# A change to a kernel

A Trainium2 kernel in Tile. Each change is traced through the code before it is run; then its result is given, and at the end why.

## The inputs

From the reference program:

~~~python
kernel_name = 'mk_xattn_seq_d4_seqx_r4_0c78a6'
~~~

The reference program's inputs, by name, type and shape:

~~~text
x: float32 [8, 256, 512]
ctx_2048: float32 [8, 256, 512]
mask_BxS2_bf1: bool [8, 256]
mask_Bx1xSxS2_ff0: float32 [8, 1, 256, 256]
L0_xattn_ln1_w: float32 [512]
L0_xattn_ln1_b: float32 [512]
L0_xattn_q_w: float32 [512, 512]
L0_xattn_q_b: float32 [512]
L0_xattn_k_w: float32 [512, 512]
L0_xattn_k_b: float32 [512]
L0_xattn_v_w: float32 [512, 512]
L0_xattn_v_b: float32 [512]
L0_xattn_cproj_w: float32 [512, 512]
L0_xattn_cproj_b: float32 [512]
L0_xattn_ln2_w: float32 [512]
L0_xattn_ln2_b: float32 [512]
L0_xattn_fc_w: float32 [512, 2048]
L0_xattn_fc_b: float32 [2048]
L0_xattn_proj_w: float32 [2048, 512]
L0_xattn_proj_b: float32 [512]
L1_xattn_w_q: float32 [512, 512]
L1_xattn_w_k: float32 [512, 512]
L1_xattn_w_v: float32 [512, 512]
L1_xattn_w_o: float32 [512, 512]
L1_xattn_alpha: float32 []
L2_xattn_Wq: float32 [512, 512]
L2_xattn_bq: float32 [512]
L2_xattn_Wk: float32 [512, 128]
L2_xattn_bk: float32 [128]
L2_xattn_Wv: float32 [512, 128]
L2_xattn_bv: float32 [128]
L2_xattn_Wo: float32 [512, 512]
L2_xattn_bo: float32 [512]
L2_xattn_gamma: float32 [512]
L2_xattn_beta: float32 [512]
L3_xattn_Wq: float32 [512, 512]
L3_xattn_Wk: float32 [512, 512]
L3_xattn_Wv: float32 [512, 512]
L3_xattn_Wo: float32 [512, 512]
L3_xattn_ln_gamma: float32 [512]
L3_xattn_ln_beta: float32 [512]
L3_xattn_gate: float32 [1]
~~~

## The kernel

This version passes the check below. Parts that the changes do not touch are left out, as marked.

~~~python
from contextlib import ExitStack
import concourse.bass as bass
import concourse.tile as tile
from concourse import mybir
from concourse.masks import make_identity
from concourse._compat import with_exitstack
F = mybir.dt.float32
R = mybir.dt.float32r
U8 = mybir.dt.uint8
AF = mybir.ActivationFunctionType
ALU = mybir.AluOpType
AX = mybir.AxisListType
PSUM = bass.MemoryType.PSUM
STAGE = 4
P = 128
D = 512
PASSES = ((0, 0), (0, 1), (1, 0))
MMUS = 1.0 / 2400.0
B0, B0E = 6.2, 9.0
B2, B3 = 9.0, 5.5
LEAD = 5
N3, NFA = 0, 5
PRIO = 100
BURST = 4000
EL2 = 18.0
GA, GC = 0.044715, 0.7978845608028654
COLS = [
# ... lines 28 to 30 left out
COFF = {}
# ... lines 32 to 35 left out
NCOL = _o
ROWS = ["cproj_b", "proj_b", "bo2", "g2", "b2", "bv2r"]
WORDS = dict(a=2048, b=1024, c=512, v=1536)
def S(s):
    o = []
    for p in s.split(","):
        k, r = p[0], p[1:].split("-")
        o += [f"{k}{i}" for i in range(int(r[0]), int(r[-1]) + 1)]
    return o
SMALL = dict(sm1=8, st6=4, negm=3, mhl3=3, mhl=2, mx=2, mT=3)
C0_SB = dict(wk="a0-1", wv="a6-7", wq="a8-9", xs="a2-5", x8="a10-11", stg="b0-2", nat="b3-6", vo="b7-8,v0",
             h="b9-10", xt="c0-3", bc="c4-5", m="c6-8")
A0_SB = dict(stack="a12-15", wc="a0-1", w8="a2-5", x8="a10-11", at="a6-7", stg="b3,b4,b6",
             P="b5,b0-2", V="v1,v0", vo="b7", nat="b8,b9", h="b10", hc="c0-3", xt="c4-7", bc="c8")
FA_SB = dict(fw="a8-9", pw="a2-3", gs="a4-5", ys="a10-11", stg="b3,b4,b6", hl="c0-3", hr="b7-8", xt="c0-3", x32="c4-7", bc="b9")
FF_SB = dict(fw="a12-13,a8-9", pw="a14-15,a2-3", gs="a0-1,a4-5", ys="a10-11", stg="b3,b4,v1,b1", hl="b10,b5",
             hr="b6,v0,b7,b8", xt="c0-1,c4-7", bc="c8")
L_SB = dict(wq="a12-13", wo="a0-1", ws="a8-9,a2", x8="a4", cx="a5,a3", ec="a6", pk="a7", at="a10-11", stack="a14-15",
            ks="b0,b1", P="b2,b6,b7", nat="b3,b4", h="b5,b10,b9,b8", nd="c0-1", V4="c4", xt="c2", p1="c8",
            bc="c5-7", V="c3", va="v0", vb="v1")
L3_SB = dict(L_SB, wk="a8-9", wv="a2,a6", x8="a4-5", st5="a3", vo="b3,b4", V="v0-1",
             xt="c2", x32="c8")
ALLP = list(range(8))
PH_PS = dict(pp=[0, 1, 2], sm=[3, 4], st=[5, 6], av=[7])
@with_exitstack
def tile_xattn_stack(
# ... lines 62 to 84 left out
    w2v: bass.AP,
    w2o: bass.AP,
    w3qT: bass.AP,
    w3kT: bass.AP,
# ... lines 89 to 91 left out
):
    nc = tc.nc
    NTOK = x.shape[0]
    NB = NTOK // 256
    NG = NB // 2
    ctx.enter_context(nc.allow_non_contiguous_dma(reason="small strided loads"))
    const = ctx.enter_context(tc.tile_pool(name="const", bufs=1))
    pool = ctx.enter_context(tc.tile_pool(name="slots", bufs=1, reuse_waits="tile"))
    banks = ctx.enter_context(tc.tile_pool(name="banks", bufs=1, space=PSUM, reuse_waits="tile"))
    uid = [0]
    used = {}
    def nm(s):
        uid[0] += 1
        return f"{s}_{uid[0]}"
    class Phase:
        def __init__(self, sb, ps):
            self.sb = {k: S(v) for k, v in sb.items()}
            self.ps = ps
        def _next(self, ring):
            k = tuple(ring)
            used[k] = used.get(k, -1) + 1
            return ring[used[k] % len(ring)]
        def T(self, shape, dt, tag):
            shape = list(shape)
            if tag in SMALL:
                return pool.tile(shape, dt, tag=tag, bufs=SMALL[tag], name=nm(tag))
            s = self._next(self.sb[tag])
            words = WORDS[s[0]]
            t = pool.tile([P, words], dt, tag=s, bufs=1, name=nm(tag))
            n = 1
            for d in shape[1:]:
                n *= d
            assert n <= words, (tag, s, shape)
            t = t[: shape[0], :n]
            if len(shape) > 2:
                names = [f"d{i}" for i in range(1, len(shape))]
                t = t.rearrange(
                    f"p ({' '.join(names)}) -> p {' '.join(names)}", **{k: d for k, d in zip(names[1:], shape[2:])}
                )
            return t
        def T8(self, tag="x8"):
            t = self.T([P, 2, 2, 2, 256], R, tag)
            return [t[:, 0], t[:, 1]]
        def PS(self, tag):
            b = self._next(self.ps[tag])
            return banks.tile([P, D], F, tag=f"bank{b}", bufs=1, name=nm(tag))
    def dram(shape, name):
        return tc.dram_tile(shape, F, name=nm(name))
    def fp(ap):
        return ap.bitcast(F)
    ident = const.tile([P, P], F, name="ident")
    make_identity(nc, ident)
    mhalf = const.tile([P, 4], F, name="mhalf")
    nc.gpsimd.memset(mhalf, -0.5)
    def split(stg, w, scale=None, lo=None):
        lo = lo or nc.gpsimd
        if scale is None:
            nc.scalar.copy(w[:, 0], stg)
            lo.tensor_tensor(w[:, 1], stg, fp(w[:, 0]), ALU.subtract)
        else:
            nc.scalar.activation(w[:, 0], stg, AF.Copy, scale=scale)
            nc.vector.scalar_tensor_tensor(w[:, 1], stg, scale, fp(w[:, 0]), ALU.mult, ALU.subtract)
    def load_w(ph, src, tag, scale=None, lo=None, stag="stg"):
        ws = []
        v = src.rearrange("(i k p) n -> i p k n", k=2, p=P)
        n = src.shape[1]
        for i in range(v.shape[0]):
            stg = ph.T([P, 2, n], F, stag)
            nc.sync.dma_start(out=stg, in_=v[i])
            w = ph.T([P, 2, 2, n], R, tag)
            split(stg, w, scale, lo)
            ws.append(w)
        return ws
    def load_hl(ph, drs, tag):
        ws = []
        for d in drs:
            w = ph.T([P, 2, 2, D], R, tag)
            nc.sync.dma_start(out=fp(w), in_=d)
            ws.append(w)
        return ws
    def sel(ws, j, kc):
        return ws[kc // 2][:, j, kc % 2, :]
    def feat_steps(pt, ws, ft, xs, n):
        k = 0
        for kc in range(4):
            for wj, xj in PASSES:
                nc.tensor.matmul(
                    pt[:, :n],
                    lhsT=sel(ws, wj, kc)[:, ft * P : (ft + 1) * P],
                    rhs=sel(xs, xj, kc),
                    start=(k == 0),
# ... lines 183 to 185 left out
                yield
    def tok_steps(pt, xs, tt, ws, n):
        k = 0
        for kc in range(4):
            for xj, wj in PASSES:
                nc.tensor.matmul(
                    pt[:, :n],
                    lhsT=sel(xs, xj, kc)[:, tt * P : (tt + 1) * P],
                    rhs=sel(ws, wj, kc),
                    start=(k == 0),
                    stop=(k == 11),
                )
                k += 1
                yield
    def feat_mm(pt, ws, ft, xs, n=D):
        run(feat_steps(pt, ws, ft, xs, n))
        return 12 * n * MMUS
    def tok_mm(pt, xs, tt, ws, n=D):
        run(tok_steps(pt, xs, tt, ws, n))
        return 12 * n * MMUS
    def feat_g(pt, ws, ft, xs, n=D):
        yield from halves(feat_steps(pt, ws, ft, xs, n), 6 * n * MMUS)
    def tok_g(pt, xs, tt, ws, n=D):
        yield from halves(tok_steps(pt, xs, tt, ws, n), 6 * n * MMUS)
    def halves(gen, us):
        for k, _ in enumerate(gen):
            if k == 5:
                yield Open(us)
    def run(gen):
        while True:
            try:
                next(gen)
            except StopIteration as e:
                return e.value
# ... lines 220 to 236 left out
        def __init__(self):
            self.q = []
            self.now = 0.0
            self.acc = 0.0
            self.step = 0
            self.even = False
            self.open = None
            self.ran = []
        def add(self, gen, hot=False):
            e = [gen, 0.0]
            if hot:
                self.q.insert(sum(1 for x in self.q if x[2]), e + [True])
            else:
                self.q.append(e + [False])
            return gen
        def tick(self, us, budget):
            self.now += us
            self.acc = min(self.acc + budget, 8.0)
            self.ran = []
            while self.acc > 0.0 and self.one():
                pass
        def one(self):
            if self.open:
                self.adv(self.open)
                return True
            for again in (False, True):
                for e in self.q:
                    if e[1] <= self.now and (not self.even or again and self.acc > 1.4 or e not in self.ran):
                        self.ran.append(e)
                        self.adv(e)
                        return True
            return False
        def adv(self, e):
            try:
                c = next(e[0])
            except StopIteration:
                self.q.remove(e)
                return
            self.open = e if isinstance(c, Open) else None
            if c < 0.0:
                e[1] = self.now - c
            else:
                self.now += c
                self.acc -= c
        def until(self, cond):
            n = 0
            while not cond():
                self.adv(self.open or self.q[n % len(self.q)])
                n += 1
                assert n < 9000
            if self.even:
                self.acc = 0.0
        def drain(self):
            while self.q:
                self.ran = []
                if not self.one():
                    self.now = min(e[1] for e in self.q)
    fill = Fillers()
    def layer_norm_tiles(ph, tiles, eps):
# ... lines 296 to 301 left out
        rs = ph.T([P, n], F, "sm1")
        nc.gpsimd.tensor_scalar(rs, mv[:, :, 1], eps, None, ALU.add)
        nc.gpsimd.tensor_tensor(rs, rs, mhalf[:, 0:n], ALU.pow)
        for i, t in enumerate(tiles):
            nc.vector.tensor_scalar(t, t, mv[:, i, 0:1], rs[:, i : i + 1], ALU.subtract, ALU.mult)
        return tiles
    def to_feat(*a, **k):
        return run(to_feat_g(*a, **k))
    def to_feat_g(ph, tiles, w=None, b=None, tag="x8"):
        n = len(tiles)
        N = n * P
        m = 4 // n
        xs = ph.T8(tag) if n == 2 else [ph.T([P, 2, 2, N], R, tag) for _ in range(2)]
        for k0 in range(0, 4, m):
# ... lines 316 to 327 left out
            else:
# ... lines 329 to 331 left out
                nc.scalar.copy(hi, x32)
                nc.gpsimd.tensor_tensor(lo, x32, fp(hi), ALU.subtract)
            if k0 + m < 4:
                yield TR
        return xs
    def feat_out(ph, b, xs, wq, qd, biases):
        g, bb = divmod(b, 2)
        for f2 in range(2):
# ... lines 340 to 344 left out
            c += feat_mm(pt[:, 256:512], wq, 2 * f2 + 1, xs, n=256)
            nat = ph.T([P, 2, 2, 256], R, "nat")
            p3 = pt.rearrange("p (i t) -> p i t", i=2)
            if biases is None:
                nc.scalar.copy(nat[:, :, 0, :], p3)
                nc.vector.tensor_tensor(nat[:, :, 1, :], p3, fp(nat[:, :, 0, :]), ALU.subtract)
            else:
                for i in range(2):
                    hi, lo = nat[:, i, 0, :], nat[:, i, 1, :]
                    bias = biases[:, 2 * f2 + i : 2 * f2 + i + 1]
                    nc.scalar.activation(hi, p3[:, i], AF.Identity, bias=bias)
                    nc.vector.scalar_tensor_tensor(lo, p3[:, i], bias, fp(hi), ALU.add, ALU.subtract)
            if qd is q2d:
                d6 = q2d[b][f2].rearrange("i (s r) h t -> s (r h) i t", s=3)
                for s, j in enumerate((0, 1, 0)):
                    nc.sync.dma_start(out=d6[s], in_=fp(nat[:, :, j]))
            else:
                for i in range(2):
                    nc.sync.dma_start(out=qd[g][2 * f2 + i][bb].rearrange("j p t -> p j t"), in_=fp(nat[:, i]))
            yield c
    class Pair(list):
        def free(self):
            free_h.append(self.slot)
    def load_pair(ph, src, tag="h"):
        if ph.sb[tag][0][0] == "b":
            t = ph.T([P, 2, D], F, tag)
            nc.sync.dma_start(out=t, in_=src)
            return [t[:, 0], t[:, 1]]
        ts = []
        for i in range(2):
            t = ph.T([P, D], F, tag)
            nc.sync.dma_start(out=t, in_=src[:, i])
            ts.append(t)
        return ts
    class Lazy:
        def __init__(self, ph):
            self.ph, self.t = ph, None
        def __getitem__(self, i):
            if self.t is None:
                self.t = self.ph.T8("at")
            return self.t[i]
    free_h = []
    def take_pair(ph, src):
        s = free_h.pop(0)
        t = pool.tile([P, WORDS[s[0]]], F, tag=s, bufs=1, name=nm("h"))[:, : 2 * D].rearrange("p (i d) -> p i d", i=2)
        nc.sync.dma_start(out=t, in_=src)
        r = Pair([t[:, 0], t[:, 1]])
        r.slot = s
        return r
    def nat_d(name):
        return [[dram([2, 2, P, 256], name) for _ in range(4)] for _ in range(NG)]
    xp = x.rearrange("(b i p) d -> b p i d", i=2, p=P)
    cp_ = ctxn.rearrange("(b i p) d -> b p i d", i=2, p=P)
    outp = out.rearrange("(b i p) d -> b p i d", i=2, p=P)
    hd = [dram([P, 2, D], "hd") for _ in range(NB)]
    h1d = [dram([P, 2, D], "h1d") for _ in range(NB)]
    h2d = [dram([P, 2, D], "h2d") for _ in range(NB)]
    k0d, q0d, k3d, q3d = (nat_d(n) for n in ("k0d", "q0d", "k3d", "q3d"))
    v0d = [dram([P, 2, 768], "v0d") for _ in range(NB)]
    v3d = [dram([P, 2, 768], "v3d") for _ in range(NB)]
    q2d = [[dram([2, 96, 4, 256], "q2d") for _ in range(2)] for _ in range(NB)]
    k2d = [dram([96, 4, 2, 256], "k2d") for _ in range(4)]
    avd = [[dram([P, D], "avd") for _ in range(4)] for _ in range(NB)]
    med = [dram([P, 2, 2, D], "med") for _ in range(2)]
    wkvd = dram([P, 2, 2, D], "wkvd")
    mnd = [dram([P, 2, 2, D], "mnd") for _ in range(2)]
    ph1 = Phase(C0_SB, dict(pp=ALLP))
    def load_ctx(ph, g):
        xs = []
        v = ctxT[:, g * D : (g + 1) * D].rearrange("(i k p) n -> i p k n", k=2, p=P)
        for i in range(2):
            stg = ph.T([P, 2, D], F, "stg")
            nc.sync.dma_start(out=stg, in_=v[i])
            t = ph.T([P, 2, 2, D], R, "xs")
            split(stg, t, None, nc.vector)
            xs.append(t)
        return xs
# ... lines 422 to 425 left out
    for i in range(2):
        for src, o, tag in ((wkv, sws, "nat"), (ctv, sxs, "stg")):
            o.append(ph1.T([P, 2, D], F, tag))
            nc.sync.dma_start(out=o[i], in_=src[i])
# ... lines 430 to 435 left out
    colst = const.tile([P, NCOL], F, name="colst")
    nc.sync.dma_start(out=colst, in_=cols_in)
    scal = const.tile([P, 2], F, name="scal")
# ... lines 439 to 445 left out
    anyv = const.tile([NB, 1], F, name="anyv")
    nc.vector.tensor_reduce(anyv, mrow, AX.X, ALU.max)
    anyv_d = dram([NB, 1], "anyv_d")
    nc.sync.dma_start(out=anyv_d, in_=anyv)
    anyb = const.tile([P, NB], F, name="anyb")
    nc.sync.dma_start(out=anyb, in_=anyv_d.rearrange("b o -> o b").to_broadcast([P, NB]))
    mrow_d = dram([NB, 256], "mrow_d")
    nc.sync.dma_start(out=mrow_d, in_=mrow)
    mb0_d = dram([NB, 256], "mb0_d")
    nc.sync.dma_start(out=mb0_d, in_=fp(mb0))
    def cols(name):
        o, n = COFF[name]
        return colst[:, o : o + n]
    def col(name, i):
        return cols(name)[:, i : i + 1]
    def bcrow(ph, name):
        t = ph.T([P, D], F, "bc")
        i = ROWS.index(name)
        nc.sync.dma_start(out=t, in_=rows_in[i : i + 1, :].to_broadcast([P, D]))
        return t
    SC32 = 1.0 / 32.0**0.5
    qbs = const.tile([P, 4], F, name="qbs")
    nc.vector.tensor_scalar(qbs, cols("qb0"), SC32, None, ALU.mult)
    def values(ph, xs, tts, wv, vd):
        for kt in range(2):
            pt = ph.PS("pp")
            c = tok_mm(pt, xs, tts + kt, wv)
            V = ph.T([P, 8, 3, 32], F, "vo")
            nc.gpsimd.memset(V[:, :, 1, :], 1.0)
            nc.scalar.copy(V[:, :, 0:3:2, :], pt.rearrange("p (v x d) -> p v x d", x=2, d=32))
            nc.sync.dma_start(out=vd[:, kt], in_=V.rearrange("p v x d -> p (v x d)"))
            yield c
    TR = 8 * 2 * P * MMUS
    class Features:
        def __init__(self, ph, src, w, bias, tag):
            self.__dict__.update(ph=ph, w=w, bias=bias)
            self.hs = load_pair(ph, src, tag)
        def make(self):
            layer_norm_tiles(self.ph, self.hs, 1e-5)
            return to_feat(self.ph, self.hs, self.w, self.bias)
    def kv0(g, xs):
# ... lines 487 to 490 left out
        for ft in range(4):
# ... lines 492 to 494 left out
            nc.vector.scalar_tensor_tensor(k32, pt, col("kb0", ft), mbc, ALU.add, ALU.mult)
            nat = ph1.T([P, 2, 2, 256], R, "nat")
            k3 = k32.rearrange("p (b t) -> p b t", b=2)
            nc.scalar.copy(nat[:, :, 0, :], k3)
            nc.gpsimd.tensor_tensor(nat[:, :, 1, :], k3, fp(nat[:, :, 0, :]), ALU.subtract)
            nc.sync.dma_start(
                out=k0d[g][ft].rearrange("b j p t -> p (b j) t"), in_=fp(nat.rearrange("p b j t -> p (b j) t"))
            )
            yield c
        for bb in range(2):
            yield from values(ph1, xs, 2 * bb, wv, v0d[2 * g + bb])
    wv = load_w(ph1, wv0, "wv")
    wv_lo = [i for i in nc.cur_bb.bb.instructions if i.engine == mybir.EngineType.Pool][-1]
    run(kv0(0, xs0))
    wq = load_w(ph1, wq0, "wq", scale=SC32)
    fs = [Features(ph1, xp[b], "l1w", "l1b", "h") for b in range(2)]
    xs1 = load_ctx(ph1, 1)
# ... lines 512 to 517 left out
        def __init__(self, ts):
            self.ts = ts
            self.i = -1
        def next(self):
            self.i += 1
            return self.ts[self.i % len(self.ts)]
    def flat(t):
        return fp(t).rearrange("p h t -> p (h t)")
    class Burst:
        def __enter__(self):
            self.prev = None
            return self
        def __call__(self, o, lhsT, rhs, start, stop):
            def mm():
                self.prev = nc.tensor.matmul(
                    o, lhsT=lhsT, rhs=rhs, start=start, stop=stop, skip_group_check=True
                ).ins
            if self.prev is None:
                mm()
            else:
                with tc.issue_after(self.prev), tc.high_priority(BURST):
                    mm()
        def __exit__(self, *a):
            return False
    class Mha:
        NCH = 4
        US = 0.6
        ELAG = 2.0
        def __init__(self, ph, st, b, ft, qd, kd, vbias):
            self.__dict__.update(ph=ph, st=st, b=b, ft=ft, vbias=vbias)
            g, bb = divmod(b, 2)
            self.qv = qd[g][ft][bb].rearrange("j (d h) t -> (j d) (h t)", h=4)
            self.kv = kd[g][ft][bb].rearrange("j (d h) t -> (j d) (h t)", h=4)
        def load(self):
            b = self.b
            self.qs, self.ks = self.st.next(), self.st.next()
            qf, kf = flat(self.qs), flat(self.ks)
            nc.sync.dma_start(out=kf[0:32], in_=self.kv[0:32])
            nc.sync.dma_start(out=kf[32:96], in_=self.kv)
            nc.sync.dma_start(out=qf[0:64], in_=self.qv)
            nc.sync.dma_start(out=qf[64:96], in_=self.qv[0:32])
            nc.sync.dma_start(
                out=fp(self.ks)[96:97], in_=mb0_d[b : b + 1, :].unsqueeze(1).to_broadcast([1, 4, 256])
            )
        def A(self, h):
# ... lines 563 to 577 left out
            if h == 3:
                m = self.mhl = ph.T([P, 2, 8], R, "mhl3")
                nc.gpsimd.tensor_copy(m[:, 0], self.negm)
                nc.gpsimd.tensor_tensor(m[:, 1], self.negm, fp(m[:, 0]), ALU.subtract)
        def B(self):
            ph = self.ph
            mp = ph.PS("pp")
            nc.tensor.transpose(mp[0:16, 0:P], fp(self.mhl.rearrange("p j c -> p (j c)")), ident)
            mT = ph.T([32, P], R, "mT")[0:16]
            nc.scalar.copy(mT, mp[0:16, 0:P])
            nc.sync.dma_start(out=flat(self.qs)[97:99], in_=fp(mT))
# ... lines 589 to 610 left out
        def AV(self, kt):
            av, ft = self.av, self.ft
            with Burst() as mm:
                for h in (2, 3, 0, 1):
                    v = 192 * ft + 96 * (h // 2) + 64 * (h % 2)
                    mm(av[32 * h : 32 * h + 32, 0:256], self.V[:, kt, v : v + 32], self.ps[kt][:, h], kt == 0, False)
                for h in (2, 3, 0, 1):
                    v = 192 * ft + 32
                    mm(av[32 * h : 32 * h + 32, 256:512], self.V[:, kt, v : v + 32], self.ps[kt][:, h], False, kt == 1)
        def D(self):
# ... lines 621 to 631 left out
            if self.vbias is None:
                nc.scalar.copy(hi, o)
                nc.gpsimd.tensor_tensor(lo, o, fp(hi), ALU.subtract)
            else:
                bias = col(self.vbias, ft)
                nc.scalar.activation(hi, o, AF.Identity, bias=bias)
                nc.vector.scalar_tensor_tensor(lo, o, bias, fp(hi), ALU.add, ALU.subtract)
        def E(self):
            pass
    def pipeline(units, before, after, budget, ordered=lambda t: False):
# ... lines 642 to 644 left out
        def keep_order(first):
            for x in nc.cur_bb.bb.instructions[first:]:
                if x.engine == mybir.EngineType.PE:
                    if prev[0] is not None:
                        tc.add_manual_dep(
                            x,
                            prev[0].name,
                            mybir.DependencyInfo(mybir.DependencyClass.NoSync, mybir.DependencyReason.DATA),
                            reason="keep_order",
                        )
                    prev[0] = x
        def finish(e):
            units[e].D()
            late.append((fill.now + units[e].ELAG, e))
# ... lines 659 to 703 left out
    tg = const.tile([P, 1], F, name="tg")
    nc.scalar.activation(tg, scal[:, 1:2], AF.Tanh)
    tc.keep_in_program_order(nc.scalar.preload_act_table_set("natural_log_exp_and_others"))
    def stacks(ph, tag, n):
        o = []
        for _ in range(n):
            t = ph.T([P, 2, 4, 256], R, tag)
            o += [t[:, 0], t[:, 1]]
        return o
    st0 = stacks(ph2, "stack", 4)
    with tc.issue_after(wv_lo):
        for t in st0:
            nc.gpsimd.memset(fp(t[96:P]), 1.0)
    def proj(ph, b, at, wo, tiles, out_tile):
        for tt in range(2):
            pt = ph.PS("pp")
            c = tok_mm(pt, at, tt, wo)
            out_tile(b, tt, pt, tiles[tt])
            yield c
    def a0_in(b):
        ts = load_pair(ph2, xp[b])
        for t in ts:
            nc.gpsimd.tensor_tensor(t, t, cb, ALU.add)
        return ts
    def a0_out(b, tt, pt, t):
        nc.vector.tensor_tensor(t, pt, t, ALU.add)
        nc.sync.dma_start(out=hd[b][:, tt], in_=t)
        done0[0] += tt
    def fold(ph, wa, wb, dr):
        for jc in range(4):
            pt = ph.PS("pp")
            c = feat_mm(pt, wa, jc, wb)
            nat = ph.T([P, 2, D], R, "nat")
            nc.scalar.copy(nat[:, 0], pt)
            nc.vector.tensor_tensor(nat[:, 1], pt, fp(nat[:, 0]), ALU.subtract)
            nc.sync.dma_start(out=dr[jc // 2][:, :, jc % 2, :], in_=fp(nat))
            yield c
    done0, kv0n, tanh_table = [0], [False], [False]
    q0n = [2]
    l3w = {}
    def l0_x(b):
        return Features(ph2, xp[b], "l1w", "l1b", "hc")
    def l3_x(b):
        return Features(ph2, cp_[b], "lng", "lnb", "hc")
    def done_by(g):
        while done0[0] < 2 * g + 2:
            yield -1.0
    def a0_fill():
# ... lines 752 to 757 left out
        for i, (f, b) in enumerate(jobs):
            if N3 and f is l0_x and b == NB - 2:
                l3w["k"] = load_w(ph2, w3kT, "w8")
            if f is l3_x and b == 0:
                l3w["v"] = load_w(ph2, w3vT, "w8")
            if i + 2 < len(jobs):
                loaded.append(jobs[i + 2][0](jobs[i + 2][1]))
# ... lines 765 to 782 left out
    def fold_all():
        for i, src in enumerate((w2k, w2v)):
            for k, t in enumerate(load_w(ph2, src, "w8")):
                nc.sync.dma_start(out=wkvd[:, i, k], in_=fp(t.rearrange("p j k n -> p (j k n)")))
        wa, wb = load_w(ph2, w1k, "w8"), load_w(ph2, w1q, "w8")
        yield 0.0
        yield from fold(ph2, wa, wb, med)
        wa, wb = load_w(ph2, w1v, "w8"), load_w(ph2, w1oT, "w8")
        yield from fold(ph2, wa, wb, mnd)
    units0 = [Mha(ph2, Ring(st0), b, ft, q0d, k0d, "vb0") for b in range(NB) for ft in range(4)]
# ... lines 793 to 795 left out
    def a0_before(t):
# ... lines 797 to 800 left out
        if t == 4:
            wcs["w"] = load_w(ph2, wc0, "wc")
        if t % 4 == 0:
            fill.until(lambda: done0[0] >= b - 1)
            V = ph2.T([P, 2, 768], F, "V")
# ... lines 806 to 809 left out
    def a0_after(t):
        if t % 4 == 1:
            res[t // 4] = a0_in(t // 4)
        if t % 4 == 3:
            last_ = t // 4 == NB - 1
            fill.add(proj(ph2, t // 4, units0[t].at, wcs["w"], res[t // 4], a0_out), hot=not last_)
    ph3 = Phase(FF_SB, dict(pp=ALLP))
    class FeedForward:
        def __init__(self):
            self.ph = Phase(FA_SB, PH_PS)
            self.n = 0
            self.fc = 0
            self.w = {}
        def load_h(self, g, tag):
            return load_pair(self.ph, hd[2 * g], tag) + load_pair(self.ph, hd[2 * g + 1], tag)
        def feats(self, hs):
            return to_feat(self.ph, layer_norm_tiles(self.ph, hs, 1e-5), "l2w", "l2b", tag="ys")
        def load(self, n):
            if n < 4 * NG:
                j = n % 4
                self.w[n] = (
                    load_w(self.ph, wfc[:, j * D : (j + 1) * D], "fw", lo=nc.gpsimd),
                    load_w(self.ph, wpr[j * D : (j + 1) * D, :], "pw", lo=nc.vector),
                )
        def start(self):
            self.pb = bcrow(self.ph, "proj_b")
            self.load(0)
            self.ys = self.feats(self.load_h(0, "hl"))
            yield 4 * TR
        def steps(self, m):
            for _ in range(m):
                n = self.n
                g, j = divmod(n, 4)
                if n not in self.w:
                    self.load(n)
                if self.ph is ph3:
                    self.load(n + 1)
                if j == 0:
                    self.hs = self.load_h(g, "hr")
                    for t in self.hs:
                        nc.gpsimd.tensor_tensor(t, t, self.pb, ALU.add)
                hs = self.hs
                fw, pw = self.w.pop(n)
                more = j == 3 and g + 1 < NG
                if more and self.ph is ph3:
                    nxt = self.load_h(g + 1, "hl")
                gs = [self.ph.T([P, 2, 2, D], R, "gs") for _ in range(2)]
                for ic in range(4):
                    pt = self.ph.PS("pp")
                    c = feat_mm(pt, fw, ic, self.ys)
                    b = col("fcb", 4 * j + ic)
                    u, v = self.ph.T([P, D], F, "xt"), self.ph.T([P, D], F, "xt")
                    nc.scalar.activation(u, pt, AF.Identity, bias=b)
                    nc.scalar.activation(v, pt, AF.Square, bias=b)
                    nc.vector.scalar_tensor_tensor(v, v, 1.0 / GA, u, ALU.add, ALU.mult)
                    nc.scalar.activation(v, v, AF.Tanh, scale=GC * GA)
                    nc.vector.scalar_tensor_tensor(u, v, 1.0, u, ALU.add, ALU.mult)
                    hi, lo = sel(gs, 0, ic), sel(gs, 1, ic)
                    nc.scalar.copy(hi, u)
                    nc.gpsimd.tensor_tensor(lo, u, fp(hi), ALU.subtract)
                    if ic == 3:
                        self.fc = n + 1
                    yield c
                if more:
                    if self.ph is not ph3:
                        nxt = self.load_h(g + 1, "hl")
                    layer_norm_tiles(self.ph, nxt, 1e-5)
                for tt in range(4):
                    pt = self.ph.PS("pp")
                    c = tok_mm(pt, gs, tt, pw)
                    nc.vector.scalar_tensor_tensor(hs[tt], pt, 0.5, hs[tt], ALU.mult, ALU.add)
                    if j == 3:
                        b, i = 2 * g + tt // 2, tt % 2
                        nc.sync.dma_start(out=h1d[b][:, i] if STAGE > 1 else outp[b][:, i], in_=hs[tt])
                    if more and tt == (1 if self.ph is ph3 else 3):
                        self.ys = to_feat(self.ph, nxt, "l2w", "l2b", tag="ys")
                    if tt == 3:
                        self.n = n + 1
                    yield c
    ff = FeedForward()
    cb = bcrow(ph2, "cproj_b")
    fill.add(a0_fill())
    pipeline(units0, a0_before, a0_after, lambda t: B0 if 2 <= t < len(units0) else B0E)
    fill.drain()
    ff.ph = ph3
    run(ff.steps((4 * NG if STAGE == 1 else 4 * NG - 1) - ff.n))
    if STAGE == 1:
        return
    ph3.ps = PH_PS
    free_h += S(L_SB["h"])
    ph5, ph6 = Phase(L_SB, PH_PS), Phase(L3_SB, PH_PS)
    bq25 = const.tile([P, 4], F, name="bq25")
    nc.gpsimd.tensor_scalar(bq25, cols("bq2"), 0.25, None, ALU.mult)
    w2od = dram([D, D], "w2od")
    for x_ in range(2):
        nc.sync.dma_start(
            out=w2od.rearrange("(c r x) n -> x c r n", r=16, x=2)[x_],
            in_=w2o.rearrange("(c x r) n -> x c r n", x=2, r=16)[x_],
        )
    zero = ph5.T([96, 2048], F, "ws")
    nc.gpsimd.memset(zero, 0.0)
    for t in k2d:
        nc.sync.dma_start(out=t.rearrange("r f u t -> r (f u t)"), in_=zero)
    keep = {}
    def kept(tag):
        if tag not in keep:
            keep[tag] = ph5.T([P, WORDS[ph5.sb[tag][0][0]]], F, tag)
        return keep[tag]
    class Context:
        def __init__(self, b):
            self.b = b
        def load(self):
            b = self.b
            self.we = load_hl(ph5, med, "ws")
            self.xs = ph5.T8("cx")
            stg = ph5.T([P, 2, 2, 256], F, "nat")
            nc.sync.dma_start(
                out=stg.rearrange("p i k n -> p (i k) n"),
                in_=ctxT[:, b * 256 : (b + 1) * 256].rearrange("(i p) n -> p i n", p=P),
            )
            for i in range(2):
                split(stg[:, i], self.xs[i])
            (w,) = load_hl(ph5, [wkvd], "ws")
            w = w.rearrange("p i s (j k n) -> p (i s) j k n", j=2, k=2)
            self.wk = [w[:, 0], w[:, 1]]
            self.wv = [w[:, 2], w[:, 3]]
        def scores_side(self, i):
            self.es = kept("ec")[:, 0:1024].rearrange("p (k t) -> p k t", k=4)
            pt = ph5.PS("pp")
            c = feat_mm(pt[:, 0:256], self.we, 2 * i, self.xs, n=256)
            yield Open(c)
            feat_mm(pt[:, 256:512], self.we, 2 * i + 1, self.xs, n=256)
            nc.scalar.copy(self.es[:, 2 * i : 2 * i + 2], pt.rearrange("p (k t) -> p k t", k=2))
            if i:
                self.wn = load_hl(ph5, mnd, "ws")
            yield c
        def kv(self):
            b, xs = self.b, self.xs
            pt = ph5.PS("pp")
            c = feat_mm(pt, self.wk, 0, xs, n=256)
            nat = ph5.T([P, 2, 2, 256], R, "nat")
            hi, lo = nat[:, 0, 0, :], nat[:, 0, 1, :]
            nc.scalar.activation(hi, pt[:, 0:256], AF.Identity, bias=col("bk2", 0))
            nc.vector.scalar_tensor_tensor(lo, pt[:, 0:256], col("bk2", 0), fp(hi), ALU.add, ALU.subtract)
            for s, j in enumerate((0, 0, 1)):
                for u in range(2):
                    r = 32 * s + 16 * u
                    nc.sync.dma_start(
                        out=k2d[b % 4][r : r + 16, :, u, :].rearrange("d f t -> (d f) t"),
                        in_=fp(nat[64 * u : 64 * u + 64, 0, j]),
                    )
            yield c
            pt = ph5.PS("pp")
            for kt in range(2):
                c = tok_mm(pt[:, kt * P : (kt + 1) * P], xs, kt, self.wv, n=P)
            tag = ("V", "vb", "va", "V4")[b % 4]
            vo = kept(tag)[:, 1024:] if tag[0] == "v" else kept(tag)
            self.vo = vo.rearrange("p (k v d) -> p k v d", k=2, v=8)
            nc.gpsimd.memset(self.vo[:, :, :, 16:32], 1.0)
            for kt in range(2):
                nc.vector.tensor_tensor(
                    self.vo[:, kt, :, 0:16],
                    pt[:, kt * P : (kt + 1) * P].rearrange("p (v d) -> p v d", d=16),
                    bvr.rearrange("p (v d) -> p v d", d=16),
                    ALU.add,
                )
            yield 2 * c
        def rows(self, kt):
            self.cp = kept("ec")[:, 1024:].rearrange("p (k n) -> p k n", k=2)
            pt = ph5.PS("pp")
            yield from tok_g(pt, self.xs, kt, self.wn)
            nc.scalar.copy(self.cp[:, kt, :], pt)
            yield 6 * D * MMUS
    class L1:
        def __init__(self, b):
            self.b = b
        def load(self):
            self.hs = hts[self.b] = take_pair(ph5, h1d[self.b])
        def features(self):
            self.xs = ph5.T([P, 4, 256], F, "x8")
            for k0 in range(0, 4, 2):
                pt = ph5.PS("pp")
                for k in range(2):
                    for i, t in enumerate(self.hs):
                        nc.tensor.transpose(
                            pt[:, (2 * k + i) * P : (2 * k + i + 1) * P], t[:, (k0 + k) * P : (k0 + k + 1) * P], ident
                        )
                nc.scalar.copy(self.xs[:, k0 : k0 + 2], pt.rearrange("p (k t) -> p k t", k=2))
                yield TR
# ... lines 999 to 1030 left out
        def transpose(self):
            tp = ph5.PS("pp")
            for kt in range(2):
                for qt in range(2):
                    nc.tensor.transpose(
                        tp[:, kt * 256 + qt * P : kt * 256 + (qt + 1) * P],
                        self.p1[:, qt, kt * P : (kt + 1) * P],
                        ident,
                    )
            self.pT = ph5.T([P, 2, 256], F, "nat")
            nc.scalar.copy(self.pT, tp.rearrange("p (k t) -> p k t", k=2))
        def output(self, cp):
# ... lines 1043 to 1056 left out
    POOL_ADDS = ((0, 1), (1, 1), (2, 1), (3, 1))
    class Gqa:
        NCH = 4
        US = 0.8
        ELAG = EL2
        def __init__(self, st, kst, b, ft):
            self.__dict__.update(ph=ph5, st=st, kst=kst, b=b, ft=ft)
        def load(self):
            self.qs, self.ks = self.st.next(), self.kst.next()
            b, (f2, i) = self.b, divmod(self.ft, 2)
            nc.sync.dma_start(out=flat(self.qs)[0:96], in_=q2d[b][f2][i].rearrange("r h t -> r (h t)"))
            nc.sync.dma_start(out=fp(self.ks)[0:96], in_=k2d[b % 4][:, self.ft])
        def A(self, h):
            ph = self.ph
# ... lines 1071 to 1082 left out
                for u in range(2):
                    t = pts[qt][:, u * 256 : (u + 1) * 256]
                    nc.vector.tensor_tensor_reduce(
                        out=t,
                        in0=t,
                        in1=self.am[:, qt, :],
                        scale=1.0,
                        scalar=-3.0e38,
                        op0=ALU.add,
                        op1=ALU.max,
                        accum_out=self.mx[:, u, h, qt : qt + 1],
                    )
            if h == 3:
                self.mhl = ph.T([P, 2, 2, 8], R, "mhl")
                m3 = self.mx.rearrange("p u h q -> p u (h q)")
                nc.vector.tensor_scalar(self.mhl[:, :, 0, :], m3, -1.0, None, ALU.mult)
                nc.vector.scalar_tensor_tensor(
                    self.mhl[:, :, 1, :], m3, -1.0, fp(self.mhl[:, :, 0, :]), ALU.mult, ALU.subtract
                )
        def B(self):
            ph = self.ph
            mp = ph.PS("pp")
            nc.tensor.transpose(mp[0:32, 0:P], fp(self.mhl.rearrange("p u j c -> p (u j c)")), ident)
            mT = ph.T([32, P], R, "mT")
            nc.scalar.copy(mT, mp[0:32, 0:P])
            nc.sync.dma_start(out=flat(self.qs)[96:100], in_=fp(mT))
        def probs(self):
            last["p"] = (last.get("p", -1) + 1) % 5
            if last["p"] % 2:
                h = 1024 * (last["p"] // 2)
                return kept("pk")[:, h : h + 1024].rearrange("p (u h t) -> p u h t", u=2, h=2)
            return ph5.T([P, 2, 2, 256], F, "P")
        def C(self, i):
            ph = self.ph
            kt, hp = divmod(i, 2)
            if i == 0:
                self.ps = []
            p = self.probs()
            for u in range(2):
                pt = ph.PS("st")
                nc.tensor.matmul(
                    pt,
                    lhsT=self.ks[0:100, u, kt * P : (kt + 1) * P],
                    rhs=self.qs[0:100, 2 * hp : 2 * hp + 2, :].rearrange("p h t -> p (h t)"),
                    start=True,
                    stop=True,
                )
                am = self.amT[:, kt, :].unsqueeze(1).to_broadcast([P, 2, 256])
                p3 = pt.rearrange("p (h t) -> p h t", h=2)
                if (i, u) in POOL_ADDS:
                    nc.scalar.copy(p[:, u], p3)
                    last["pool"] = nc.gpsimd.tensor_tensor(p[:, u], p[:, u], am, ALU.add).ins
                else:
                    nc.vector.tensor_tensor(p[:, u], p3, am, ALU.add)
            pf = p.rearrange("p u h t -> p (u h t)")
            last["act"] = nc.scalar.activation(pf, pf, AF.Exp).ins
            self.ps.append(p)
        def AV(self):
            with Burst() as mm:
                for kt in (1, 0):
                    for hp in (1, 0):
                        for u in range(2):
                            g = 2 * u + hp
                            mm(
                                self.av[32 * g : 32 * g + 32, :],
                                self.vo[:, kt, 2 * self.ft + u, :],
                                self.ps[2 * kt + hp][:, u].rearrange("p h t -> p (h t)"),
                                kt == 1,
                                kt == 0,
                            )
        def D(self):
            self.av = self.ph.PS("av")
            self.AV()
            done2[0] += 1
            ph = self.ph
            b, ft = self.b, self.ft
            avs = ph.T([P, D], F, "xt")
            nc.scalar.copy(avs, self.av)
            nc.sync.dma_start(out=avd[b][ft], in_=avs)
            self.nd = ph.T([P, 2, 256], F, "nd")
            dv = avd[b][ft].rearrange("(g n r) (x t) -> n g r x t", g=4, n=2, x=2)
            for n in range(2):
                nc.sync.dma_start(out=self.nd[:, n, :], in_=dv[n])
        def E(self):
            with tc.issue_after(last["act"]), tc.issue_after(last["pool"]):
                self.E_()
        def E_(self):
            nd, ft = self.nd, self.ft
            nc.scalar.activation(nd[:, 1, :], nd[:, 1, :], AF.Ln)
            nc.scalar.activation(nd[:, 1, :], nd[:, 1, :], AF.Exp, scale=-1.0)
            nc.gpsimd.tensor_tensor(nd[:, 0, :], nd[:, 0, :], nd[:, 1, :], ALU.mult)
            hi, lo = self.at[ft // 2][:, 0, ft % 2, :], self.at[ft // 2][:, 1, ft % 2, :]
            nc.gpsimd.tensor_copy(hi, nd[:, 0, :])
            nc.gpsimd.tensor_tensor(lo, nd[:, 0, :], fp(hi), ALU.subtract)
    hts, vos, rows = {}, {}, {}
    wts = {}
    posted = set()
    ready, k3n, done2 = [0], [N3], [0]
    def l12_fill():
        c = Context(0)
        c.load()
        a = L1(0)
        a.load()
        for i in range(2):
            yield from c.scores_side(i)
        yield from a.features()
        yield from a.scores(c.es)
        yield from c.kv()
        a.transpose()
        for kt in range(2):
            yield from c.rows(kt)
        yield from a.output(c.cp)
        vos[0] = c.vo
        while ff.fc < 4 * NG:
            yield -0.5
        wts["q2"] = load_w(ph5, w2q, "wq", scale=0.25, stag="nat")
        xs = to_feat(ph5, hts[0])
        rows["bo"], rows["g"], rows["b"] = (bcrow(ph5, n) for n in ("bo2", "g2", "b2"))
        for t in hts[0]:
            nc.gpsimd.tensor_tensor(t, t, rows["bo"], ALU.add)
        yield 2 * TR
        c = Context(1)
        c.load()
        a = L1(1)
        a.load()
        yield from feat_out(ph5, 0, xs, wts["q2"], q2d, bq25)
        ready[0] += 1
        for i in range(2):
            yield from c.scores_side(i)
        yield from c.kv()
        yield from a.features()
        for kt in range(2):
            yield from c.rows(kt)
        prog.update(side=1, rows=1, score=0, out=0)
        vos[1] = c.vo
        ctxs[1] = c
        fill.add(context_fill())
        for b in range(1, NB):
            while fill.step < 4 * b - LEAD or prog["side"] < b:
                yield -1.0
            if b > 1:
                yield from a.features()
            yield from a.scores(ctxs[b].es)
            prog["score"] = b
            a.transpose()
            yield TR
            while prog["rows"] < b:
                yield -1.0
            yield from a.output(ctxs[b].cp)
            prog["out"] = b
            xs = yield from to_feat_g(ph5, hts[b])
            for t in hts[b]:
                nc.gpsimd.tensor_tensor(t, t, rows["bo"], ALU.add)
            yield TR
            if b + 1 < NB:
                while not free_h:
                    yield -1.0
                a = L1(b + 1)
                a.load()
            yield from feat_out(ph5, b, xs, wts["q2"], q2d, bq25)
            ready[0] += 1
        fill.add(l3_fill())
# ... lines 1245 to 1263 left out
    def l3_fill():
        w = dict(
            q=load_w(ph6, w3qT, "wq", scale=SC32, stag="nat"),
            k=load_w(ph6, w3kT, "wk", stag="nat"),
            v=load_w(ph6, w3vT, "wv", stag="nat"),
        )
        nq, nk = 0, N3
        def multiply(job):
            kind, b, xs = job
            if kind == "q":
                yield from feat_out(ph6, b, xs, w["q"], q3d, None)
                ready[0] += 1
            else:
                yield from feat_out(ph6, b, xs, w["k"], k3d, None)
                yield from values(ph6, xs, 0, w["v"], v3d[b])
                k3n[0] += 1
        made = loaded = None
        while True:
            job = None
            if not free_h:
                pass
            elif nq < NB and nq in posted and (nq <= nk or nk == NB):
                job = ("q", nq, take_pair(ph6, h2d[nq]))
                nq += 1
            elif nk < NB and nk <= nq + 3:
                job = ("k", nk, take_pair(ph6, cp_[nk]))
                nk += 1
            if not (job or made or loaded):
                if nq == nk == NB:
                    return
                yield -1.0
                continue
            nxt = None
            if loaded:
                kind, b, hs = loaded
                if kind == "k":
                    layer_norm_tiles(ph6, hs, 1e-5)
                nxt = (kind, b, to_feat(ph6, hs, *(("lng", "lnb") if kind == "k" else ())))
                hs.free()
                yield 2 * TR
            if made:
                yield from multiply(made)
            made, loaded = nxt, job
    def l2_post(b, at):
        hb = hts[b]
        for tt in range(2):
            pt = ph5.PS("pp")
            yield from tok_g(pt, at, tt, wts["o2"])
            nc.vector.tensor_tensor(hb[tt], pt, hb[tt], ALU.add)
            yield 6 * D * MMUS
        ys = layer_norm_tiles(ph5, hb, 1e-6)
        for tt in range(2):
            nc.gpsimd.tensor_tensor(ys[tt], ys[tt], rows["g"], ALU.mult)
            nc.gpsimd.tensor_tensor(ys[tt], ys[tt], rows["b"], ALU.add)
            nc.sync.dma_start(out=h2d[b][:, tt], in_=ys[tt])
        hb.free()
        posted.add(b)
        if b == NB - 1:
            wts["o3"] = load_w(ph5, w3oT, "wo", stag="nat")
    gco = const.tile([P, NB], F, name="gco")
    nc.vector.reciprocal(gco, anyb)
    nc.vector.tensor_tensor(gco, gco, anyb, ALU.mult)
    nc.vector.tensor_scalar(gco, gco, tg, None, ALU.mult)
    def a3_out(b, tt, pt, t):
        nc.vector.scalar_tensor_tensor(t, pt, gco[:, b : b + 1], t, ALU.mult, ALU.add)
        nc.sync.dma_start(out=outp[b][:, tt], in_=t)
        if tt:
            res[b].free()
    n2 = 4 * NB
    bvr = const.tile([P, P], F, name="bvr")
    nc.sync.dma_start(out=bvr, in_=rows_in[5:6, 0:P].to_broadcast([P, P]))
    fill.add(mix(ff.steps(1), l12_fill()))
    fill.even = True
    fill.until(lambda: ff.n == 4 * NG)
    tc.keep_in_program_order(nc.scalar.preload_act_table_set("natural_log_exp_and_others"))
    st = stacks(ph5, "stack", 2)
    kst = [ph5.T([P, 4, 256], R, "ks") for _ in range(2)]
    one = const.tile([4, 256], F, name="one")
    nc.gpsimd.memset(one, 1.0)
    for t in kst:
        nc.gpsimd.memset(fp(t), 0.0)
        for i in range(4):
            u = i % 2
            nc.sync.dma_start(out=fp(t)[96 + 2 * u : 98 + 2 * u, i, :], in_=one[0:2])
    for t in st:
        nc.gpsimd.memset(fp(t[96:P]), 0.0)
    ring2 = Ring(st)
    ringk = Ring([t[:, 2 * i : 2 * i + 2] for t in kst for i in range(2)])
    ring3 = Ring([])
    units = [Gqa(ring2, ringk, b, ft) for b in range(NB) for ft in range(4)]
    units += [Mha(ph6, ring3, b, ft, q3d, k3d, None) for b in range(NB) for ft in range(4)]
    def before2(t):
        if t % 4:
            return
        b = t // 4
        fill.until(lambda: ready[0] > b)
        if b == 0:
            wts["o2"] = load_w(ph5, w2od, "wo", stag="nat")
        m = kept(("va", "vb")[b % 2])[:, 0:1024].rearrange("p (i k n) -> p i k n", i=2, k=2)
        am, amT = m[:, 0], m[:, 1]
        nc.sync.dma_start(out=am, in_=amask[b].rearrange("(q p) k -> p q k", p=P))
        nc.sync.dma_start(out=amT, in_=amaskT[b].rearrange("(q p) k -> p q k", p=P))
        at = Lazy(ph5)
        for ft in range(4):
            units[t + ft].__dict__.update(am=am, amT=amT, vo=vos[b], at=at)
    def before3(t):
        b, ft = divmod(t - n2, 4)
        if b == 1 and ft == 0:
            free_h.append("a7")
        if b == 0:
            if ft == 0:
                ring3.ts = stacks(ph6, "st5", 1) + [st[0], st[1], kst[0], st[2], st[3], kst[1]]
            for t_ in ring3.ts[2 * ft : 2 * ft + 2]:
                nc.gpsimd.memset(fp(t_[96:P]), 1.0)
        if ft == 0:
            fill.until(lambda: ready[0] > NB + b and k3n[0] > b)
            V = ph6.T([P, 2, 768], F, "V")
            nc.sync.dma_start(out=V, in_=v3d[b])
            at = Lazy(ph5)
            for i in range(4):
                units[t + i].__dict__.update(V=V, at=at)
    def after(t):
        b = (t % n2) // 4
        if t >= n2 and t % 4 == 1:
            res[b] = take_pair(ph6, h2d[b])
        if t % 4 == 3:
            if t < n2:
                fill.add(l2_post(b, units[t].at), hot=True)
            else:
                fill.until(lambda: "o3" in wts)
                fill.add(proj(ph5, b, units[t].at, wts["o3"], res[b], a3_out), hot=True)
    pipeline(
        units,
        lambda t: before2(t) if t < n2 else before3(t),
        after,
        lambda t: (10.0 if t < 3 else B2) if t < n2 else B3,
        lambda t: 2 <= t < n2 - 6,
    )
    fill.drain()
_OUTS = [((8, 256, 512), "float32")]
def _layout(inputs):
    import numpy as np
    g = {k: np.asarray(v) for k, v in inputs.items()}
    def c(a):
        return np.ascontiguousarray(a)
    def headw(w):
        return c(w.reshape(512, 4, 4, 32).transpose(0, 1, 3, 2).reshape(512, 512))
    def vcol(v, n):
        return v.reshape(n, 128).T
    def headv(v):
        return v.reshape(4, 4, 32).transpose(0, 2, 1).reshape(4, 128).T
    nb = g["x"].shape[0]
    L0, L1, L2, L3 = "L0_xattn_", "L1_xattn_", "L2_xattn_", "L3_xattn_"
    colp = {
        "qb0": headv(g[L0 + "q_b"]),
        "kb0": headv(g[L0 + "k_b"]),
        "vb0": vcol(g[L0 + "v_b"], 4),
        "l1w": vcol(g[L0 + "ln1_w"], 4),
        "l1b": vcol(g[L0 + "ln1_b"], 4),
        "l2w": vcol(g[L0 + "ln2_w"], 4),
        "l2b": vcol(g[L0 + "ln2_b"], 4),
        "fcb": vcol(g[L0 + "fc_b"], 16),
        "bq2": g[L2 + "bq"].reshape(4, 2, 4, 16).transpose(0, 1, 3, 2).reshape(4, 128).T,
        "bk2": g[L2 + "bk"].reshape(4, 2, 16).transpose(1, 2, 0).reshape(128, 1),
        "lng": vcol(g[L3 + "ln_gamma"], 4),
        "lnb": vcol(g[L3 + "ln_beta"], 4),
    }
    cols = c(np.concatenate([colp[n] for n, _ in COLS], axis=1))
    pad = np.zeros((512,), np.float32)
    pad[:128] = g[L2 + "bv"]
    rows = c(np.stack([g[L0 + "cproj_b"], g[L0 + "proj_b"], g[L2 + "bo"], g[L2 + "gamma"], g[L2 + "beta"], pad]))
    scal = c(np.stack([g[L1 + "alpha"].reshape(1), g[L3 + "gate"].reshape(1)], axis=1))
    ctx = g["ctx_2048"].reshape(nb * 256, 512)
    am = g["mask_Bx1xSxS2_ff0"].reshape(nb, 256, 256)
    w2q = g[L2 + "Wq"].reshape(512, 4, 2, 4, 16).transpose(0, 1, 2, 4, 3).reshape(512, 512)
    w2k = g[L2 + "Wk"].reshape(512, 4, 2, 16).transpose(0, 2, 3, 1).reshape(512, 128)
    return {
        "x": c(g["x"].reshape(nb * 256, 512)),
        "ctxn": c(ctx),
        "ctxT": c(ctx.T),
        "kmask": c(g["mask_BxS2_bf1"]).view(np.int32),
        "amask": c(am),
        "amaskT": c(am.transpose(0, 2, 1)),
        "cols": cols,
        "rows": rows,
        "scal": scal,
        "wq0": headw(g[L0 + "q_w"]),
        "wk0": headw(g[L0 + "k_w"]),
        "wv0": c(g[L0 + "v_w"]),
        "wc0": c(g[L0 + "cproj_w"]),
        "wfc": c(g[L0 + "fc_w"]),
        "wpr": c(g[L0 + "proj_w"]),
        "w1q": c(g[L1 + "w_q"]),
        "w1k": c(g[L1 + "w_k"]),
        "w1v": c(g[L1 + "w_v"]),
        "w1oT": c(g[L1 + "w_o"].T),
        "w2q": c(w2q),
        "w2k": c(w2k),
        "w2v": c(g[L2 + "Wv"]),
        "w2o": c(g[L2 + "Wo"]),
        "w3qT": headw(g[L3 + "Wq"].T),
        "w3kT": headw(g[L3 + "Wk"].T),
        "w3vT": c(g[L3 + "Wv"].T),
        "w3oT": c(g[L3 + "Wo"].T),
    }
def kernel(**inputs):
    import numpy as _np
    import concourse.bacc as _bacc
    import concourse.tile as _tile
    from concourse import mybir as _mybir
    from concourse.bass_utils import run_bass_kernel_spmd as _run
    nc = _bacc.Bacc("TRN2", target_bir_lowering=False, num_devices=1)
    shape = _np.asarray(inputs["x"]).shape
    arrays, args = {}, []
    for name, a in _layout(inputs).items():
        arrays[f"in_{name}_dram"] = a
        args.append(
            nc.dram_tensor(f"in_{name}_dram", a.shape, _mybir.dt.from_np(a.dtype), kind="ExternalInput").ap()
        )
    ntok = shape[0] * shape[1]
    args.append(nc.dram_tensor("out_0_dram", (ntok, shape[2]), _mybir.dt.float32, kind="ExternalOutput").ap())
    with _tile.TileContext(nc, schedule_with_timeline_sim=True) as tc:
        tile_xattn_stack(tc, *args)
    r = _run(nc, [arrays], core_ids=[0])
    return r.results[0]["out_0_dram"].reshape(shape)
~~~

## The check

Each version is built for the chip and then run in the instruction-level simulator with its race detector on. The run must end, and the outputs must be finite and agree with the reference within bounds. A version can fail by a data race, a semaphore race, a deadlock, NaN or inf, wrong values, a read of memory that it has not written, or a refusal by the build. The simulator fills memory that was never written with NaN and refuses most reads of bytes that still belong to an earlier tile. Tile gives a tile its slot at its first write; tiles of one tag take their slots in the order in which the code first writes them, while other ready work may be reordered; a deadlock over slots is found when the kernel is built.

## Change 1, to the kernel above

~~~diff
--- before.py
+++ after.py
@@ -900,16 +900,6 @@
     ph5, ph6 = Phase(L_SB, PH_PS), Phase(L3_SB, PH_PS)
     bq25 = const.tile([P, 4], F, name="bq25")
     nc.gpsimd.tensor_scalar(bq25, cols("bq2"), 0.25, None, ALU.mult)
-    w2od = dram([D, D], "w2od")
-    for x_ in range(2):
-        nc.sync.dma_start(
-            out=w2od.rearrange("(c r x) n -> x c r n", r=16, x=2)[x_],
-            in_=w2o.rearrange("(c x r) n -> x c r n", x=2, r=16)[x_],
-        )
-    zero = ph5.T([96, 2048], F, "ws")
-    nc.gpsimd.memset(zero, 0.0)
-    for t in k2d:
-        nc.sync.dma_start(out=t.rearrange("r f u t -> r (f u t)"), in_=zero)
     keep = {}
     def kept(tag):
         if tag not in keep:
@@ -1160,7 +1150,7 @@
             nc.scalar.copy(avs, self.av)
             nc.sync.dma_start(out=avd[b][ft], in_=avs)
             self.nd = ph.T([P, 2, 256], F, "nd")
-            dv = avd[b][ft].rearrange("(g n r) (x t) -> n g r x t", g=4, n=2, x=2)
+            dv = avd[b][ft].rearrange("(g n r) (x t) -> n (r x) g t", g=4, n=2, x=2)
             for n in range(2):
                 nc.sync.dma_start(out=self.nd[:, n, :], in_=dv[n])
         def E(self):
@@ -1358,7 +1348,7 @@
         b = t // 4
         fill.until(lambda: ready[0] > b)
         if b == 0:
-            wts["o2"] = load_w(ph5, w2od, "wo", stag="nat")
+            wts["o2"] = load_w(ph5, w2o, "wo", stag="nat")
         m = kept(("va", "vb")[b % 2])[:, 0:1024].rearrange("p (i k n) -> p i k n", i=2, k=2)
         am, amT = m[:, 0], m[:, 1]
         nc.sync.dma_start(out=am, in_=amask[b].rearrange("(q p) k -> p q k", p=P))
@@ -1460,7 +1450,7 @@
         "w2q": c(w2q),
         "w2k": c(w2k),
         "w2v": c(g[L2 + "Wv"]),
-        "w2o": c(g[L2 + "Wo"]),
+        "w2o": c(g[L2 + "Wo"].reshape(4, 4, 2, 16, 512).transpose(0, 3, 2, 1, 4).reshape(512, 512)),
         "w3qT": headw(g[L3 + "Wq"].T),
         "w3kT": headw(g[L3 + "Wk"].T),
         "w3vT": c(g[L3 + "Wv"].T),
~~~

### Trace

1. The hunks in the diff's order, with what each touches.
 - Hunk 1a removes the DRAM scratch `w2od` and its two DMAs, which permuted the rows of `w2o`.
 - Hunk 1b removes `zero = ph5.T([96, 2048], F, "ws")`, its GpSimd memset, and the four DMAs `out=t.rearrange("r f u t -> r (f u t)"), in_=zero` into `k2d[0..3]`. It touches the ring `ws` (a8, a9, a2) and four DRAM tiles of [96, 4, 2, 256].
 - Hunk 2 changes the source view `dv` of the `nd` loads from `n g r x t` to `n (r x) g t`.
 - Hunk 3 makes `load_w` for `wts["o2"]` read `w2o` directly.
 - Hunk 4 permutes `w2o` on the host.

2. Rows of the output weight. In the old device copy, `"(c x r) n"` becomes `(c r x)`, with c = 512/32 = 16. With c = 4·ft + g, new row ft·128 + g·32 + 2r + x takes Wo row ft·128 + g·32 + 16x + r. The new host code does `reshape(4, 4, 2, 16, 512).transpose(0, 3, 2, 1, 4)`. Its axes are (ft, g, x, r, n), becoming (ft, r, x, g, n). Row ft·128 + 8r + 4x + g therefore holds Wo row ft·128 + 32g + 16x + r. Question: does the attention side produce its rows in that order?

3. Rows of `nd`. `avd[b][ft]` is [128, 512], split as g=4, n=2, r=16 and x=2, t=256. The strides are g: 32·512, n: 16·512, r: 512, x: 256, t: 1. Grouping `(r x)` is a legal single stride, since 512 = 2·256, and gives 32 steps of 256. `dv[n]` is [32, 4, 256], which is 32768 elements, and `self.nd[:, n, :]` is [128, 256], also 32768. In flat order partition p = 4·(2r + x) + g = 8r + 4x + g. That is the row order of step 2.
 Sample: g=3, r=5, x=1 gives p = 47 on both sides, and the host puts Wo row 96 + 16 + 5 = 117 there. Numerator n=0 and denominator n=1 share this order, so `E_` still pairs each value with its own denominator. Innermost runs remain 256 contiguous floats. The permutation closes.

4. The `load_w` of `w2o`. The source is an external [512, 512] input, and `"(i k p) n -> i p k n"` yields two [128, 2, 512] loads. The staging tag `nat` and the tag `wo` are unchanged. With `w2od` gone no DRAM dependency remains to order, because the input is never written. This closes.

5. The ring `ws` loses its first tile. Before, `zero` took a8, and `Context(0)` took a9 and a2 for `med`, a8 for `wkvd`, then a9 and a2 for `mnd`. Now it takes a8 and a9, then a2, then a8 and a9. Question: does a8 or a9 still hold a feed-forward weight that the code reads later?
 `FF_SB` rotates `fw` through a12-13 and a8-9, and `pw` through a14-15 and a2-3. The removed memset wrote a8 before `mix(ff.steps(1), l12_fill())` was added, so the last step's `fw` pair, still to be read, is likely not the one on a8-9 but the one on a12-13. `load` moves a whole pair at a time, so a9 is free along with a8, and the first two tiles no longer need a2. `mix` and `context_fill` are partly left out, so the later interleaving is not followed in detail. Each context still draws five tiles from three slots, and the printed lines show no new cycle.

6. Now the `k2d` rows: who writes them before `Gqa.load` reads them? The remaining printed writer is `Context.kv`:
 `out=k2d[b % 4][r : r + 16, :, u, :].rearrange("d f t -> (d f) t")` with `r = 32 * s + 16 * u`.
 First trips:
 - s=0, u=0 writes rows 0–15 of plane u=0.
 - s=0, u=1 writes rows 16–31 of plane u=1.
 - s=1, u=0 writes rows 32–47 of plane 0; u=1 writes rows 48–63 of plane 1.
 - Last, s=2: rows 64–79 of plane 0 and rows 80–95 of plane 1.
 Plane 0 therefore never receives rows 16–31, 48–63 and 80–95. Plane 1 never receives rows 0–15, 32–47 and 64–79. Exactly half of each tile stays unwritten: 48 of 96 rows per plane, for all four f. Later contexts (b=4 reuses `k2d[0]`) write the same halves again.

7. What is read: `nc.sync.dma_start(out=fp(self.ks)[0:96], in_=k2d[b % 4][:, self.ft])`. The source is [96, 2, 256], all rows of both planes. For unit t=0 (b=0, ft=0) it brings in the unwritten rows 16–31 of plane 0.
 Could the zero in `kst` stand in? `nc.gpsimd.memset(fp(t), 0.0)` clears the whole `kst` tile, but it precedes the load in the code. The load covers partitions 0–95 completely, so the zeros there are overwritten with the scratch contents. Only partitions 96 and up keep the memset and the ones. The suspicion stays open and grows.

8. Whether the stale half can cancel. `C` multiplies `lhsT=self.ks[0:100, u, ...]` by `rhs=self.qs[0:100, 2 * hp : 2 * hp + 2, :]`, contracting over all 100 partitions. Head group u=0 needs partitions 16–31 of plane 0 to be exact zeros, because `qs` carries the query rows of the other half there: the view `"i (s r) h t -> s (r h) i t"` fills all 96 rows of `q2d`.
 By the Trainium skill's tensor engine page, a matmul computes `lhsT.T @ rhs`, so every contracted row enters the sum. NaN times any value is NaN, so even zero queries would not mask it. Parts of `scores` and `Gqa.A` are left out, but `C` and `load` are fully printed.

9. Where it goes. The memory was never written, and the check's simulator holds NaN in such bytes. The DMA moves that NaN into `ks`, and the DMA itself is in bounds and within a live tile. `pt` in `C` becomes NaN in every element, the mask add keeps it, and `nc.scalar.activation(pf, pf, AF.Exp)` receives it. From there it reaches `av`, `avd`, `nd`, `at`, `wts["o2"]` and `h2d`, so the output is NaN if the run goes that far.

10. Waits that went with the removed block. Tile generates the semaphores, and `kv` writes and `Gqa.load` reads remain ordered through the DRAM tile `k2d`. No race arises from the removal.

11. Weighing. The permutation of Wo and `nd` is consistent, and the `ws` shift shows no cycle. The missing zeroing of half of every `k2d` tile is certain on every schedule and is met at the first GQA unit. It is an unwritten read in origin. Since unwritten bytes are filled with NaN rather than belonging to an earlier tile, the forecast is that NaN appears in the scores; a report naming the unwritten read itself is the second possibility.

Verdict before the run: it produces NaN or inf (chance of passing: 4 in 100).

### Result

The version produced NaN or inf.

~~~text
NonfiniteError: k2d_121_193 has 24576 nan elements, 50%
~~~

## Trying a fix

Steps 6 and 7 found this fault. The message's 24576 NaN elements are half of the 96·4·2·256 = 196608 bytes' worth of fp32 words only if each word counts once: 96·4·2·256 is 196608 elements, so 24576 is 50% of 49152, one [96, 2, 256] slice `k2d[b % 4][:, self.ft]`. The zeroing of `k2d` has to return.

~~~diff
--- before.py
+++ after.py
@@ -901,4 +901,8 @@
     bq25 = const.tile([P, 4], F, name="bq25")
     nc.gpsimd.tensor_scalar(bq25, cols("bq2"), 0.25, None, ALU.mult)
+    zero = ph5.T([96, 2048], F, "ws")
+    nc.gpsimd.memset(zero, 0.0)
+    for t in k2d:
+        nc.sync.dma_start(out=t.rearrange("r f u t -> r (f u t)"), in_=zero)
     keep = {}
     def kept(tag):
~~~

All 96 rows of both planes are zeroed before `kv` writes its half, so the load of `ks` reads only written bytes. The ring `ws` regains its first tile on a8 and with it the slot order of the passing kernel. The remaining risk is the row permutation of `nd` and `w2o`, which this fault hid; steps 2 and 3 show it closing, and the new view stays within the DMA's dimensions. Chance of passing: 93 in 100.

The patched version passed the check.

The run confirms that zeroing `k2d` suffices, with the new `dv` view and host `w2o` order in the same version; it was not run on a chip. The patch cures the fault and gives up dropping the zero fill. Another place, not tried, is `Gqa.load`, copying into each plane only the rows `kv` wrote there; the other rows would then keep the zeros of `nc.gpsimd.memset(fp(t), 0.0)` on `kst`. "half of the 96·4·2·256 = 196608 bytes' worth" is false: 196608 counts elements, and their half is 98304.

## Why change 1 failed

The deciding rule is the check's on memory that was never written: `Gqa.load` reads all 96 rows of both planes of `k2d`, of which `kv` writes only half. That these rows must also be zero comes from the code: `C` contracts `self.ks[0:100, u, ...]` with `self.qs[0:100, ...]`, and `q2d` fills all 96 query rows. Before the change, the `zero` DMAs wrote every row before `kv` overwrote half.

On a chip the off-plane rows would add whatever DRAM held, times real queries, to the scores; nothing printed makes fresh DRAM zero, so wrong results would be expected (not run).

The trace in hindsight. The forecast was right, by the right cause. Steps 6 and 7 decided it.

Step 11 is false in "the forecast is that NaN appears in the scores": the message names `k2d_121_193`, the DRAM source of the load, so the NaN was caught before any score that uses that load. Step 9 is false where it lists `wts["o2"]` among what the NaN reaches: that weight is loaded from the input `w2o`, and only its product with `at` would be NaN. By the message, the rest of step 9's path from `ks` onward was not reached.

The patched version keeps the new `dv` view and host permutation, which bears out steps 2 to 4. It also restores `zero` to the `ws` ring, so it does not run the shifted rotation in step 5; change 1 did, and as it reached the simulator it had no deadlock over slots. Step 5 itself rested partly on the left-out `mix` and `context_fill`, and inferred a free a8-9 pair from the removed memset.

To carry over. When a change removes the zeroing of a scratch tensor, list the elements that its remaining writers cover and compare them with all that its readers take. Zeros that a later contraction needs must still come from some write.
